# A change to a kernel

A Trainium2 kernel in raw Bass. Each change is traced through the code before it is run; then its result is given, and at the end why.

## The inputs

From the reference program:

~~~python
kernel_name = 'mk_conv_seq_d4_conv_nchw1024_f5b9f1'
~~~

The reference program's inputs, by name, type and shape:

~~~text
x: float32 [2, 1024, 64, 64]
L0_conv_w1: float32 [256, 1024, 1, 1]
L0_conv_g1: float32 [256]
L0_conv_b1: float32 [256]
L0_conv_m1: float32 [256]
L0_conv_v1: float32 [256]
L0_conv_w_off: float32 [18, 256, 3, 3]
L0_conv_b_off: float32 [18]
L0_conv_w2: float32 [256, 256, 3, 3]
L0_conv_g2: float32 [256]
L0_conv_b2: float32 [256]
L0_conv_m2: float32 [256]
L0_conv_v2: float32 [256]
L0_conv_w3: float32 [1024, 256, 1, 1]
L0_conv_g3: float32 [1024]
L0_conv_b3: float32 [1024]
L0_conv_m3: float32 [1024]
L0_conv_v3: float32 [1024]
L1_conv_w1: float32 [256, 1024, 1, 1]
L1_conv_w2: float32 [256, 256, 3, 3]
L1_conv_w3: float32 [1024, 256, 1, 1]
L1_conv_scale1: float32 [256]
L1_conv_bias1: float32 [256]
L1_conv_scale2: float32 [256]
L1_conv_bias2: float32 [256]
L1_conv_scale3: float32 [1024]
L1_conv_bias3: float32 [1024]
L2_conv_w1: float32 [256, 1024, 1, 1]
L2_conv_gn1_scale: float32 [256]
L2_conv_gn1_bias: float32 [256]
L2_conv_w_off: float32 [27, 256, 3, 3]
L2_conv_b_off: float32 [27]
L2_conv_w2: float32 [256, 256, 3, 3]
L2_conv_gn2_scale: float32 [256]
L2_conv_gn2_bias: float32 [256]
L2_conv_w3: float32 [1024, 256, 1, 1]
L2_conv_gn3_scale: float32 [1024]
L2_conv_gn3_bias: float32 [1024]
L3_conv_w_conv1: float32 [256, 1024]
L3_conv_bn1_s: float32 [256]
L3_conv_bn1_b: float32 [256]
L3_conv_wq: float32 [256, 256]
L3_conv_bnq_s: float32 [256]
L3_conv_bnq_b: float32 [256]
L3_conv_wk: float32 [256, 256]
L3_conv_bnk_s: float32 [256]
L3_conv_bnk_b: float32 [256]
L3_conv_wv: float32 [256, 256]
L3_conv_bnv_s: float32 [256]
L3_conv_bnv_b: float32 [256]
L3_conv_pos_h: float32 [256, 3, 1]
L3_conv_pos_w: float32 [256, 1, 3]
L3_conv_bnatt_s: float32 [256]
L3_conv_bnatt_b: float32 [256]
L3_conv_w_conv3: float32 [1024, 256]
L3_conv_bn3_s: float32 [1024]
L3_conv_bn3_b: float32 [1024]
~~~

## The kernel

This version passes the check below. Parts that the changes do not touch are left out, as marked.

~~~python
from contextlib import ExitStack, contextmanager
import numpy as np
import concourse.bass as bass
from concourse import mybir
ALU = mybir.AluOpType
ACT = mybir.ActivationFunctionType
AX = mybir.AxisListType
F32 = mybir.dt.float32
U32 = mybir.dt.uint32
ds = bass.ds
P = 128
NB = 2
CIN, CB = 1024, 256
KI, KB = CIN // P, CB // P
H = W = 64
FR = H + 2
PIX = H * W
TP = 512
RT = TP // W
NT = PIX // TP
SUB = TP // P
NSUB = NT * SUB
TAPS = 9
# ... lines 24 to 26 left out
HEADS, HD = 32, 8
HG = P // HD
# ... lines 29 to 32 left out
NOFF = {0: 18, 2: 27}
PARAMS = [("L0_g1", KB), ("L0_b1", KB), ("L0_m1", KB), ("L0_v1", KB),
# ... lines 35 to 43 left out
COLUMN, NPAR = {}, 0
for _name, _n in PARAMS:
# ... lines 46 to 61 stand in the diff
        sems = {}
        def sem(name):
            if name not in sems:
                sems[name] = ctx.enter_context(nc.semaphore(name))
            return sems[name]
        def settle(e):
            e.sem_inc(sem(f"settled_{e.engine.name}"), 1)
        @contextmanager
        def pairs(e, n=NT):
            settle(e)
            with e.Fori(0, n // 2) as i:
                yield i * 2
# ... lines 74 to 83 left out
        def tile_of(a, b, t):
            return a[b].rearrange("(k p) n -> p k n", p=P)[:, :, ds(t * TP, TP)]
        hp = sb("hp", [P, KB, FR, FR])
        hq = sb("hq", [P, KB, FR, FR])
# ... lines 88 to 90 left out
        woffs = sb("woffs", [P, TAPS, KB, 27])
        wqkvs = sb("wqkvs", [P, 3, KB, CB])
        X = [sb("X0", [P, KI, TP]), sb("X1", [P, KI, TP])]
        mid = sb("mid", [P, KB, TP])
        arena = sb("arena", [P, 10592])
# ... lines 96 to 108 stand in the diff
        coefw = sb("coefw", [P, 2, 4, UNITS])
        idxw = sb("idxw", [P, 2, UNITS], U32)
        stats = sb("stats", [P, KI, NT, 6])
# ... lines 112 to 118 stand in the diff
        def view(t, at, *shape):
            n = int(np.prod(shape))
            v = t[:, at:at + n]
            if len(shape) == 2:
                return v.rearrange("p (a b) -> p a b", a=shape[0])
            if len(shape) == 3:
                return v.rearrange("p (a b c) -> p a b c", a=shape[0], b=shape[1])
# ... lines 126 to 132 stand in the diff
        ring = view(arena, 0, RING, 4, CB)
        samp = view(arena, RING * 1024, 2, SUB, CB)
        sampT = view(arena, RING * 1024 + 2048, 2, KB, TP)
        qb = view(arena, 0, KB, PIX)
        lg = view(arena, 8192, SUB, KB * TAPS * HG)
        acc_v = view(arena, 8192 + 1152, KB, TP)
# ... lines 139 to 144 stand in the diff
        acc_ps = ps[:, 6:8, :].rearrange("p a (s c) -> p (a s) c", c=CB)
# ... lines 146 to 148 left out
        DER = {1: (0, KB), 2: (4, KB), 3: (8, KI)}
# ... lines 150 to 152 left out
        def inner(frame, c, t):
            return frame[:, c, ds(t * RT + 1, RT), 1:W + 1]
        def shifted(frame, c, t, tap):
            return frame[:, c, ds(t * RT + tap // 3, RT), tap % 3:tap % 3 + W]
        def rows(ap):
            return ap.rearrange("p (r w) -> p r w", w=W)
# ... lines 159 to 163 left out
        def sbias(key, m):
            s, b = SCALE_BIAS[key]
            return col(s, m), col(b, m)
        TAIL3 = {"C0": lambda m: bn0(3, m), "D": lambda m: sbias("L1_3", m),
                 "H": lambda m: sbias("bn3", m)}
# ... lines 169 to 183 stand in the diff
            sp.dma_start(tab.rearrange("(p r n) -> p r n", p=P, r=17),
                         arena[:, 0:n17].rearrange("p (a n) -> p a n", a=1).broadcast_to([P, 17, n17]))\
# ... lines 186 to 217 left out
            with sp.Fori(0, NB) as b:
                sp.dma_start(w1s[:, :, :], w1[0]).then_inc(sem("w_A"), 16)
                load_tiles(x, b, "A_ld", lambda g0, u: sp.wait_ge(sem("A_mm"), g0 * 2 + 2 * u + 6))
                sp.dma_start(woffs[:, :, :, 0:18], woff[0]).then_inc(sem("w_B0"), 16)
                sp.dma_start(w2s[:, :, :, :], w2[0]).then_inc(sem("w_C0"), 16)
                sp.dma_start(w3s[:, :, :], w3[0]).then_inc(sem("w_C0"), 16)
                sp.wait_ge(sem("A_mm"), b * (2 * NT) + 2 * NT + 4)
# ... lines 225 to 231 stand in the diff
                sp.wait_ge(sem("C0_c1"), b * (2 * NT) + 2 * NT)
                sp.dma_start(w2s[:, :, :, :], w2[1]).then_inc(sem("w_D"), 16)
                sp.dma_start(w3s[:, :, :], w3[1]).then_inc(sem("w_D"), 16)
                sp.dma_start(w1s[:, :, :], w1[2]).then_inc(sem("w_D"), 16)
# ... lines 236 to 255 left out
                        sp.wait_ge(sem("G_rs"), g0 * KI + u * KI + KI + 8)
# ... lines 257 to 261 left out
                sp.wait_ge(sem("G_rs"), b * (NT * KI) + (NT - 1) * KI + 8)
# ... lines 263 to 268 left out
        def _(pool):
# ... lines 270 to 278 left out
                    .then_inc(sem("s_inv"), 1)
# ... lines 280 to 291 stand in the diff
                for u in range(2):
                    pool.wait_ge(sem(bname + f"_st{u}"), b * (NT * 32) + NT * 32)
                with pairs(pool) as t0:
                    g0 = b * NT + t0
                    for u in range(2):
# ... lines 297 to 300 left out
                        for n in range(UNITS):
# ... lines 302 to 304 left out
                            nc.gpsimd.indirect_dma_start(
                                out=ring[:, n % RING, :, :].rearrange("p a b -> p (a b)"), out_offset=None,
                                in_=tab_rows,
# ... lines 308 to 313 stand in the diff
                gathers("C0", "B0", b)
                for i in (1, 2, 3):
# ... lines 316 to 323 left out
                    if i == 1:
# ... lines 325 to 349 stand in the diff
            pe.wait_ge(sem("s_const"), 16 * 8)
# ... lines 351 to 358 left out
            def conv3(m, bank, src):
                for c in range(KB):
# ... lines 361 to 367 stand in the diff
                        pe.wait_ge(sem(name + "_win"), g0 + u + 1)
                        pe.wait_ge(sem(name + "_tev"), g0 + u + 1)
                        for s in range(SUB):
# ... lines 371 to 388 stand in the diff
                    pe.wait_ge(sem(name + "_cmb"), g0 * UNITS + u * UNITS + 4 * k + 4 + 40)
# ... lines 390 to 394 left out
                    tr.then_inc(sem(name + "_tr"), 1)
                turn(0)
                for k in range(TAPS):
                    if k + 1 < TAPS:
                        turn(k + 1)
                    K = u * TAPS + k
                    pe.wait_ge(sem(name + "_ev"), g0 * TAPS + K + 3)
                    for c in range(KB):
                        for m in range(KB):
                            mm = pe.matmul(ps[:, 4 + m, :], w2s[:, k, c, m * P:(m + 1) * P],
# ... lines 405 to 416 stand in the diff
            def norm(i, b):
# ... lines 418 to 420 left out
                    .then_inc(sem("N_pe"), 1)
# ... lines 422 to 427 stand in the diff
                with pairs(pe) as t0:
                    g0 = b * NT + t0
                    for u in range(2):
                        pe.wait_ge(sem(f"A_ld{u}"), g0 * 8 + 16)
                        pe.wait_ge(sem("A_ev"), g0 * 2 + 2 * u + 2)
# ... lines 433 to 439 stand in the diff
                with pairs(pe) as t0:
# ... lines 441 to 450 left out
                with pairs(pe) as t0:
                    g0 = b * NT + t0
                    for u in range(2):
# ... lines 454 to 460 left out
                        mm.then_inc(sem("D_mm"), 2)
                        tail("D", g0, u, g0 * 2 + u * 2 + 4, True)
                        pe.wait_ge(sem("D_ev"), g0 * 2 + u * 2 + 2)
                        pe.wait_ge(sem("D_bs"), g0 * 2 + u * 2 + 2)
# ... lines 465 to 471 stand in the diff
                with pairs(pe) as t0:
# ... lines 473 to 485 left out
                            pe.wait_ge(sem("F_bs"), g0 * KI + u * KI + m + 1)
# ... lines 487 to 491 left out
                with pairs(pe) as t0:
                    g0 = b * NT + t0
                    for u in range(2):
# ... lines 495 to 497 left out
                        for j in range(3):
                            for m in range(KB):
# ... lines 500 to 502 left out
                                    pe.wait_ge(sem("G_vev"), g0 * 2 + u * 2 + m + 1)
# ... lines 504 to 506 left out
                                mm.then_inc(sem("G_qk"), 1)
# ... lines 508 to 548 stand in the diff
            act.wait_ge(sem("s_der"), 3)
            act.wait_ge(sem("s_pads"), 2)
            def turn_b(name, b):
# ... lines 552 to 558 stand in the diff
                                tt[:, u, 2 * i:2 * i + 2, :].rearrange("p s c -> p (s c)"),
                                ps[:, 2 * u + i, :], ACT.Copy)
                        last.then_inc(sem(name + "_tev"), 1)
            def deform(name, g0, u):
                def turned(k):
                    K = u * TAPS + k
                    act.wait_ge(sem(name + "_tr"), g0 * TAPS + K + 3)
# ... lines 566 to 570 left out
                for k in range(TAPS):
# ... lines 572 to 581 left out
# ... lines 582 to 601 stand in the diff
                    for u in range(2):
                        act.wait_ge(sem("A_mm"), g0 * 2 + 2 * u + 6)
# ... lines 604 to 612 left out
                        act.wait_ge(sem("C0_mm"), g0 * TAPS + u * TAPS + TAPS + 2)
# ... lines 614 to 647 left out
                        act.wait_ge(sem("C2_mm"), g0 * TAPS + u * TAPS + TAPS + 2)
# ... lines 649 to 665 left out
                with pairs(act) as t0:
                    g0 = b * NT + t0
                    for u in range(2):
# ... lines 669 to 674 left out
                        for j in range(2):
                            for m in range(KB):
                                act.wait_ge(sem("G_qk"), g0 * 6 + u * 6 + 2 * j + m + 1)
                                s, t = sbias(("bnq", "bnk")[j], m)
                                dst = inner(hp, m, t0 + u) if j else rows(qb[:, m, ds((t0 + u) * TP, TP)])
# ... lines 680 to 708 stand in the diff
            nc.vector.memset(arena[:, 0:TABLE // (P * 17)], 0.0).then_inc(sem("s_zero"), 1)
            nc.vector.memset(hp[:, :, :, :], 0.0).then_inc(sem("s_pads"), 1)
            nc.vector.memset(hq[:, :, :, :], 0.0).then_inc(sem("s_pads"), 1)
# ... lines 712 to 717 left out
            for i in (1, 2, 3):
# ... lines 719 to 727 left out
                nc.vector.tensor_tensor(der[:, at + n:at + 2 * n], par[:, bb:bb + n],
                                        der[:, at + n:at + 2 * n], ALU.subtract).then_inc(sem("s_der"), 1)
            for c in range(KB):
# ... lines 731 to 741 stand in the diff
# ... lines 742 to 746 left out
                dve.wait_ge(sem(name + "_of"), b * NT + NT + 2)
# ... lines 748 to 774 left out
            def offsets(name, li, n, b):
# ... lines 776 to 786 stand in the diff
                    .then_inc(sem(name + "_cst"), 1)
                dve.wait_ge(sem(name + "_cst"), g0 + u + 1)
                for n0 in range(0, UNITS, 2):
                    k = n0 // SUB
                    K = u * TAPS + k
                    for j in (1, 2, 3):
                        for n in (n0, n0 + 1):
# ... lines 794 to 802 left out
                            if j == 3 and n % SUB == 0:
                                dve.wait_ge(sem(name + "_tr"), g0 * TAPS + K + 1)
                            dst = acc_ps[:, n % 4, :] if j < 3 else samp[:, K % 2, s, :]
                            nc.vector.scalar_tensor_tensor(
                                dst, ring[:, n % RING, j, :],
# ... lines 808 to 819 stand in the diff
# ... lines 820 to 844 left out
            def tile_stats(read, banks, name, g0, t, u, n):
                for m in range(n):
# ... lines 847 to 852 stand in the diff
                with pairs(dve) as t0:
# ... lines 854 to 863 left out
                dve.wait_ge(sem("D_bs"), b * (2 * NT) + 2 * NT + 2)
# ... lines 865 to 880 left out
                dve.wait_ge(sem("F_bs"), b * (KI * NT) + KI * NT + 8)
                norm(3, b)
                dve.wait_ge(sem("N_st"), b * 3 + 3)
                with pairs(dve) as t0:
                    g0 = b * NT + t0
                    for u in range(2):
# ... lines 887 to 891 left out
                                .then_inc(sem("G_rs"), 1)
                        for m in range(KB):
                            dve.wait_ge(sem("G_qk"), g0 * 6 + u * 6 + 4 + m + 1)
                            s, t = sbias("bnv", m)
                            nc.vector.tensor_scalar(inner(hq, m, t0 + u), rows(ps[:, 6 + m, :]), s, t,
# ... lines 897 to 957 stand in the diff
    a = {k: np.asarray(v) for k, v in inputs.items()}
# ... lines 959 to 970 left out
    order0 = [2 * k for k in range(TAPS)] + [2 * k + 1 for k in range(TAPS)]
    order2 = list(range(TAPS, 2 * TAPS)) + list(range(TAPS)) + list(range(2 * TAPS, 3 * TAPS))
    par = np.concatenate([channels(a[n.replace("_", "_conv_", 1)]) for n, _ in PARAMS], axis=1)
# ... lines 974 to 980 stand in the diff
    gx = p[:, None, None] % W + tap % 3 - 1 + 0 * sub[None, :, None]
    grid = np.stack([gy, gx], axis=1).reshape(P, 2, NSUB * TAPS)
    arrays = {
# ... lines 984 to 987 left out
# ... lines 988 to 998 stand in the diff
# ... lines 999 to 1004 left out
# ... lines 1005 to 1010 stand in the diff
~~~

## The check

Each version is built for the chip and then run in the instruction-level simulator with its race detector on. The run must end, and the outputs must be finite and agree with the reference within bounds. A version can fail by a data race, a semaphore race, a deadlock, NaN or inf, wrong values, a read of memory that it has not written, or a refusal by the build. The simulator fills memory that was never written with NaN and refuses most reads of bytes that still belong to an earlier tile. The race detector takes semaphore waits and drains, with what follows from them, as order. Queue order serves between TensorE's matmuls and transposes, except in the row-tile case below; on another engine it does not order a compute instruction's write after an earlier compute instruction's read, whatever the distance. It also counts as data races, when nothing orders them, two engines on one PSUM bank and 32-partition quadrant, reads included; two matmuls from different row tiles of one tiling mode into one bank and quadrant; and two Pool instructions in which different Q7 cores both read or both write the same 16 partitions, the cores being counted from each operand's start partition. A wait on an engine's compute instruction covers its earlier compute instructions. Most reads of SBUF or PSUM bytes last written under another tensor's name are refused, padding included.

## Change 1, to the kernel above

~~~diff
--- before.py
+++ after.py
@@ -46,16 +46,16 @@
     COLUMN[_name] = (NPAR, _n)
     NPAR += _n
 PRIMED = {
-    "tensor": {"A_mm": 4, "B0_pe": 2, "B2_pe": 2, "C0_tr": 2, "C0_mm": 2, "C2_tr": 2, "C2_mm": 2,
+    "tensor": {"A_mm": 4, "B0_tr": 2, "B2_tr": 2, "C0_tr": 2, "C0_mm": 2, "C2_tr": 2, "C2_mm": 2,
                "D_c3": 8, "H_lg": 4, "H_br": 4},
     "scalar": {"A_ev": 4, "B0_tev": 2, "B2_tev": 2, "C0_ev": 2, "C2_ev": 2, "C0_h": 2, "C2_d": 2,
                "D_mid": 2, "D_ev": 2, "F_ev": 8, "G_mid": 2, "G_qev": 4, "H_mid": 2},
     "vector": {"B0_of": 2, "B2_of": 2, "C0_cmb": 40, "C2_cmb": 40, "C0_rs": 8, "C2_bs": 2,
                "D_rs": 8, "D_bs": 2, "F_bs": 8, "G_rs": 8, "G_vev": 2, "H_rs": 8, "H_pv": 4},
-    "gpsimd": {"H_ac": 4},
+    "gpsimd": {"H_ac": 2},
     "sync": {"B0_ttf": 2, "B2_ttf": 2, "F_xf": 2},
 }
-def build(nc, x, w1, w2, w3, woff, boff, wqkv, params, pos, ident_d, headsel_d, gmat_d, grid_d, out):
+def build(nc, x, w1, w2, w3, woff, boff, wqkv, params, pos, ident_d, headstrip_d, gmat_d, grid_d, out):
     with ExitStack() as ctx:
         def sb(name, shape, dt=F32):
             return ctx.enter_context(nc.sbuf_tensor(name, shape, dt))
@@ -96,13 +96,12 @@
         par = sb("par", [P, NPAR])
         der = sb("der", [P, 40])
         ident = sb("ident", [P, P])
-        headsel = sb("headsel", [P, HG])
+        headstrip = sb("headstrip", [P, 2 * P - HG])
         gmat = sb("gmat", [P, 2, P])
         grid = sb("grid", [P, 2, NSUB * TAPS])
-        boffs = sb("boffs", [P, 2, 27])
+        boffs = sb("boffs", [32, 2])
         posc = sb("posc", [P, KB, 6])
         posk = sb("posk", [P, KB, TAPS])
-        possel = sb("possel", [P, KB, TAPS, HG])
         half = sb("half", [P, 1])
         coef = sb("coef", [P, 4, NSUB * TAPS])
         idxf = sb("idxf", [P, NSUB * TAPS])
@@ -112,7 +111,7 @@
         mv = sb("mv", [P, KI, 2])
         gnt = sb("gnt", [P, 5, KI])
         gns = sb("gns", [P, 2, KI])
-        qs = sb("qs", [P, KB, TP])
+        spare = sb("spare", [P, KB, TP])
         mx = sb("mx", [P, SUB, 2 * HG])
         smx = sb("smx", [P, SUB, 2 * HG])
         rmx = sb("rmx", [P, SUB, 2 * HG])
@@ -126,7 +125,7 @@
             if len(shape) == 4:
                 return v.rearrange("p (a b c d) -> p a b c d", a=shape[0], b=shape[1], c=shape[2])
             return v
-        win = view(arena, 0, 2 * 3, KB, (RT + 2) * W)
+        win = view(arena, 0, 2, KB, TP)
         tt = view(arena, 7680, 2, SUB, CB)
         offs = view(arena, 9728, NSUB, 27)
         tmp = view(arena, 0, 9, NSUB * TAPS)
@@ -139,6 +138,7 @@
         wide = w1s[:, :, :].rearrange("p k o -> p (k o)").rearrange("p (r s c) -> p r s c", r=4, s=SUB)
         w2flat = w2s[:, :, :, :].rearrange("p a b c -> p (a b c)")
         ytile = w2flat[:, 0:KI * TP].rearrange("p (k n) -> p k n", k=KI)
+        logit = [spare[:, 0, :], spare[:, 1, :], w2flat[0:2 * HG, 8 * TP:9 * TP]]
         kprod = w2flat[:, 0:4 * TP].rearrange("p (k n) -> p k n", k=4)
         vprod = w2flat[:, 4 * TP:8 * TP].rearrange("p (k n) -> p k n", k=4)
         ps = ctx.enter_context(nc.psum_tensor("ps", [P, 8, TP], F32))
@@ -169,15 +169,27 @@
         GN = {1: (KB, 0, "L2_gn1"), 2: (KB, 0, "L2_gn2"), 3: (KI, 1, "L2_gn3")}
         GN_STEPS = 4
         COEF_STEPS = {"B0": 17, "B2": 20}
+        def taps(ap):
+            return ap.rearrange("p (k h) -> p k h", k=TAPS)
+        def taps_last(ap):
+            return ap.rearrange("p (k h) -> p h k", k=TAPS)
+        def heads(ap, s):
+            return ap[:, s, :].rearrange("p (a h) -> p a h", a=1).broadcast_to([P, TAPS, HEADS])
+        def attention(e, b, first, step):
+            first(b * NT, 0, 0)
+            with pairs(e, NT - 2) as t0:
+                for u in range(2):
+                    step(b * NT + t0 + u, t0 + u, u, True)
+            step(b * NT + (NT - 2), NT - 2, 0, True)
+            step(b * NT + (NT - 1), NT - 1, 1, False)
         block = ctx.enter_context(nc.Block())
         @block.sync
         def _(sp):
             prime(sp, "sync")
-            for dst, src in ((par[:, :], params), (ident[:, :], ident_d), (headsel[:, :], headsel_d),
+            for dst, src in ((par[:, :], params), (ident[:, :], ident_d), (headstrip[:, :], headstrip_d),
                              (gmat[:, :, :], gmat_d), (grid[:, :, :], grid_d),
                              (posc[:, :, :], pos),
-                             (boffs[:, 0, 0:18], boff[0].partition_broadcast(P)),
-                             (boffs[:, 1, 0:27], boff[2].partition_broadcast(P))):
+                             (boffs[0:18, 0:1], boff[0]), (boffs[0:27, 1:2], boff[2])):
                 sp.dma_start(dst, src).then_inc(sem("s_const"), 16)
             sp.wait_ge(sem("s_zero"), 1)
             n17 = TABLE // (P * 17)
@@ -225,7 +237,7 @@
                 sp.dma_start(w1s[:, :, :], w1[1]).then_inc(sem("w_C0"), 16)
                 sp.wait_ge(sem("s_tabz"), 16)
                 store_table("B0", b)
-                sp.wait_ge(sem("B0_pe"), b * NT + NT + 2)
+                sp.wait_ge(sem("B0_cm"), b * NT + NT)
                 sp.dma_start(woffs[:, :, :, :], woff[2]).then_inc(sem("w_B2"), 16)
                 load_tiles(x, b, "C0_ld", stored("C0_xst", "C0_c1"))
                 all_stored("C0_xst", b)
@@ -280,12 +292,9 @@
             def windows(name, frame, b):
                 with pairs(pool) as t0:
                     for u in range(2):
-                        pool.wait_ge(sem(name + "_pe"), b * NT + t0 + u + 1)
-                        for dx in range(3):
-                            for c in range(KB):
-                                last = nc.gpsimd.tensor_copy(
-                                    rows(win[:, 3 * u + dx, c, :]),
-                                    frame[:, c, ds((t0 + u) * RT, RT + 2), dx:dx + W])
+                        pool.wait_ge(sem(name + "_tr"), b * NT + t0 + u + 1)
+                        for c in range(KB):
+                            last = nc.gpsimd.tensor_copy(rows(win[:, u, c, :]), inner(frame, c, t0 + u))
                         last.then_inc(sem(name + "_win"), 1)
             def gathers(name, bname, b):
                 pool.wait_ge(sem(bname + "_ch"), b * COEF_STEPS[bname] + COEF_STEPS[bname])
@@ -308,6 +317,21 @@
                                 in_offset=bass.IndirectOffsetOnAxis(
                                     ap=idxw[:, u, s * TAPS + k:s * TAPS + k + 1], axis=1))\
                                 .then_inc(sem(name + f"_g{n % RING}"), 16)
+            def first(g, t, u):
+                for s in range(SUB):
+                    pool.wait_ge(sem("H_rc"), g * 4 + s + 1)
+                    nc.gpsimd.tensor_tensor(taps(lg[:, s, :]), taps(lg[:, s, :]), heads(rmx, s), ALU.mult)\
+                        .then_inc(sem("H_at"), 1)
+            def step(g, t, u, more):
+                for k in range(1, TAPS):
+                    for c in range(KB):
+                        i = (k - 1) * KB + c
+                        pool.wait_ge(sem("H_pv"), g * 18 + k * KB + c + 1 + 4)
+                        pool.wait_ge(sem("H_ac"), g * 16 + i + 1 + 2)
+                        nc.gpsimd.tensor_tensor(acc_v[:, c, :], acc_v[:, c, :],
+                                                vprod[:, i % 4, :], ALU.add).then_inc(sem("H_ac"), 1)
+                if more:
+                    first(g + 1, t + 1, 1 - u)
             with pool.Fori(0, NB) as b:
                 pool.wait_ge(sem("A_ev"), b * (2 * NT) + 2 * NT + 4)
                 windows("B0", hp, b)
@@ -325,25 +349,7 @@
                         pool.wait_ge(sem("N1_ok"), b + 1)
                 pool.wait_ge(sem("G_qev"), b * (4 * NT) + 4 * NT + 4)
                 pool.wait_ge(sem("G_vev"), b * (2 * NT) + 2 * NT + 2)
-                with pairs(pool) as t0:
-                    g0 = b * NT + t0
-                    for u in range(2):
-                        t, pj = t0 + u, 0
-                        pool.wait_ge(sem("H_qs"), g0 + u + 1)
-                        for j in range(KB * TAPS):
-                            if j % 3 != 2:
-                                continue
-                            c, k = divmod(j, TAPS)
-                            pool.wait_ge(sem("H_lg"), g0 * 18 + u * 18 + j + 1)
-                            nc.gpsimd.tensor_tensor(rows(kprod[:, (u * 18 + j) % 4, :]), shifted(hp, c, t, k),
-                                                    rows(qs[:, c, :]), ALU.mult).then_inc(sem("H_pp"), 1)
-                        for c in range(KB):
-                            for k in range(1, TAPS):
-                                i = c * (TAPS - 1) + k - 1
-                                pool.wait_ge(sem("H_pv"), g0 * 18 + u * 18 + c * TAPS + k + 5)
-                                pool.wait_ge(sem("H_ac"), g0 * 16 + u * 16 + i + 4)
-                                nc.gpsimd.tensor_tensor(acc_v[:, c, :], acc_v[:, c, :],
-                                                        vprod[:, i % 4, :], ALU.add).then_inc(sem("H_ac"), 1)
+                attention(pool, b, first, step)
         @block.tensor
         def _(pe):
             prime(pe, "tensor")
@@ -361,7 +367,14 @@
                     mm = pe.matmul(ps[:, bank, :], w3s[:, c, m * P:(m + 1) * P], src(c),
                                    start=(c == 0), stop=(c == KB - 1))
                 return mm
-            def phase_b(name, n, b):
+            def phase_b(name, frame, n, b):
+                def turn_offsets(g0, u):
+                    pe.wait_ge(sem(name + "_ot"), g0 + u + 1)
+                    pe.wait_ge(sem(name + "_of"), g0 + u + 1)
+                    for s in range(SUB):
+                        tr = pe.transpose(ps[:, 6 + u, s * 32:s * 32 + n],
+                                          spare[0:n, u, s * P:(s + 1) * P], ident[0:n, 0:n])
+                    tr.then_inc(sem(name + "_pe"), 1)
                 with pairs(pe) as t0:
                     g0 = b * NT + t0
                     for u in range(2):
@@ -371,18 +384,17 @@
                             for c in range(KB):
                                 tr = pe.transpose(
                                     ps[:, 2 * u + s // 2, (s % 2) * CB + c * P:(s % 2) * CB + (c + 1) * P],
-                                    win[:, 3 * u + 1, c, (1 + 2 * s) * W:(3 + 2 * s) * W], ident[:, :])
+                                    win[:, u, c, s * P:(s + 1) * P], ident[:, :])
                         tr.then_inc(sem(name + "_tr"), 1)
-                        pe.wait_ge(sem(name + "_of"), g0 + u + 1)
-                        for s in range(SUB):
-                            for k in range(TAPS):
-                                for c in range(KB):
-                                    mm = pe.matmul(
-                                        ps[:, 4 + u, s * 32:s * 32 + n],
-                                        win[:, 3 * u + k % 3, c, (2 * s + k // 3) * W:(2 * s + k // 3 + 2) * W],
-                                        woffs[:, k, c, 0:n], start=(k == 0 and c == 0),
-                                        stop=(k == TAPS - 1 and c == KB - 1))
-                        mm.then_inc(sem(name + "_pe"), 1)
+                        if u == 1:
+                            turn_offsets(g0, 0)
+                        for k in range(TAPS):
+                            for c in range(KB):
+                                mm = pe.matmul(ps[0:n, 4 + u, :], woffs[:, k, c, 0:n],
+                                               shifted(frame, c, t0 + u, k), start=(k == 0 and c == 0),
+                                               stop=(k == TAPS - 1 and c == KB - 1))
+                        mm.then_inc(sem(name + "_cm"), 1)
+                    turn_offsets(g0, 1)
             def deform(name, g0, u):
                 def turn(k):
                     K = u * TAPS + k
@@ -405,12 +417,12 @@
                                            sampT[:, K % 2, c, :], start=(k == 0 and c == 0),
                                            stop=(k == TAPS - 1 and c == KB - 1))
                     mm.then_inc(sem(name + "_mm"), 1)
-            def tail(name, g0, u, mid_count, banks_busy):
+            def tail(name, g0, u, mid_count, banks_busy, banks=(0, 1, 2, 3)):
                 pe.wait_ge(sem(name + "_mid"), mid_count)
                 for m in range(KI):
                     if m >= 4 or banks_busy:
                         pe.wait_ge(sem(name + "_rs"), g0 * KI + u * KI + m + 5)
-                    conv3(m, m % 4, lambda c: mid[:, c, :]).then_inc(sem(name + "_c3"), 1)
+                    conv3(m, banks[m % 4], lambda c: mid[:, c, :]).then_inc(sem(name + "_c3"), 1)
             def next_conv1(name, g0, u, bank):
                 conv1(X[u], bank, lambda k: pe.wait_ge(sem(name + "_xo"), g0 * KI + u * KI + k + 1))\
                     .then_inc(sem(name + "_c1"), 2)
@@ -422,6 +434,43 @@
                 pe.wait_ge(sem("N_sp"), b * 3 + i)
                 pe.matmul(ps[:, 1, 0:n], gmat[:, which, :], gnt[:, 0, 0:n], start=True, stop=True)\
                     .then_inc(sem("N_pe"), 1)
+            def logits(g, u, j):
+                k, c = divmod(j, KB)
+                m = 2 * HG if k == TAPS - 1 else P
+                at = P - HG - (k % 4) * 2 * HG - c * HG
+                if j == 0:
+                    pe.wait_ge(sem("H_sub"), g * 4)
+                pe.wait_ge(sem("H_pd"), g * 18 + j + 1)
+                pe.matmul(ps[0:m, k // 4, :], headstrip[:, at:at + m], kprod[:, (u * 18 + j) % 4, :],
+                          start=(k % 4 == 0 and c == 0), stop=(c == KB - 1 and (k % 4 == 3 or k == TAPS - 1)))\
+                    .then_inc(sem("H_lg"), 1)
+            def turn_logits(g):
+                pe.wait_ge(sem("H_lt"), g * 3 + 3)
+                for s in range(SUB):
+                    for i in range(3):
+                        m = P if i < 2 else 2 * HG
+                        tr = pe.transpose(ps[:, s, i * P:i * P + m], logit[i][0:m, s * P:(s + 1) * P],
+                                          ident[0:m, 0:m])
+                    tr.then_inc(sem("H_px"), 1)
+            def first(g, t, u):
+                for j in range(KB * TAPS):
+                    logits(g, u, j)
+                turn_logits(g)
+            def step(g, t, u, more):
+                pe.wait_ge(sem("H_rs"), g * KI + 8)
+                for j in range(KB * TAPS):
+                    if more:
+                        logits(g + 1, 1 - u, j)
+                    J = u * 18 + j
+                    pe.wait_ge(sem("H_wd"), g * 18 + j + 1)
+                    pe.wait_ge(sem("H_pv"), g * 18 + j + 1)
+                    for s in range(SUB):
+                        tr = pe.transpose(ps[:, 4 + J % 4, s * P:(s + 1) * P],
+                                          wide[:, J % 4, s, :], ident[:, :])
+                    tr.then_inc(sem("H_br"), 1)
+                if more:
+                    turn_logits(g + 1)
+                tail("H", g, 0, g * 2 + 4, False, (4, 5, 6, 7))
             with pe.Fori(0, NB) as b:
                 pe.wait_ge(sem("w_A"), b * 16 + 16)
                 pe.wait_ge(sem("H_rs"), b * (NT * KI) + 8)
@@ -433,7 +482,7 @@
                         conv1(X[u], 2 * u).then_inc(sem("A_mm"), 2)
                 pe.wait_ge(sem("w_B0"), b * 16 + 16)
                 pe.wait_ge(sem("A_ev"), b * (2 * NT) + 2 * NT + 4)
-                phase_b("B0", NOFF[0], b)
+                phase_b("B0", hp, NOFF[0], b)
                 pe.wait_ge(sem("w_C0"), b * 48 + 48)
                 pe.wait_ge(sem("B0_tev"), b * NT + NT + 2)
                 pe.wait_ge(sem("B0_of"), b * NT + NT + 2)
@@ -465,7 +514,7 @@
                         next_conv1("D", g0, u, 6)
                 norm(1, b)
                 pe.wait_ge(sem("w_B2"), b * 16 + 16)
-                phase_b("B2", NOFF[2], b)
+                phase_b("B2", hq, NOFF[2], b)
                 pe.wait_ge(sem("w_C2"), b * 16 + 16)
                 pe.wait_ge(sem("B2_tev"), b * NT + NT + 2)
                 pe.wait_ge(sem("B2_of"), b * NT + NT + 2)
@@ -508,41 +557,7 @@
                 pe.wait_ge(sem("w_H"), b * 16 + 16)
                 pe.wait_ge(sem("G_qev"), b * (4 * NT) + 4 * NT + 4)
                 pe.wait_ge(sem("G_vev"), b * (2 * NT) + 2 * NT + 2)
-                pe.wait_ge(sem("s_possel"), KB * TAPS)
-                with pairs(pe) as t0:
-                    g0 = b * NT + t0
-                    for u in range(2):
-                        pe.wait_ge(sem("H_qs"), g0 + u + 1)
-                        pe.wait_ge(sem("H_rs"), g0 * KI + u * KI + 8)
-                        for c in range(KB):
-                            for s in range(SUB):
-                                pe.matmul(ps[:, s, c * TAPS * HG:(c + 1) * TAPS * HG],
-                                          qs[:, c, s * P:(s + 1) * P],
-                                          possel[:, c, :, :].rearrange("p k h -> p (k h)"),
-                                          start=(c == 0), stop=False, skip_group_check=True)
-                        pd = pp = 0
-                        for j in range(KB * TAPS):
-                            if j % 3 == 2:
-                                pp += 1
-                                pe.wait_ge(sem("H_pp"), g0 * 6 + u * 6 + pp)
-                            else:
-                                pd += 1
-                                pe.wait_ge(sem("H_pd"), g0 * 12 + u * 12 + pd)
-                            for s in range(SUB):
-                                mm = pe.matmul(ps[:, s, j * HG:(j + 1) * HG],
-                                               kprod[:, (u * 18 + j) % 4, s * P:(s + 1) * P],
-                                               headsel[:, :], start=False, stop=(j == KB * TAPS - 1),
-                                               skip_group_check=True)
-                            mm.then_inc(sem("H_lg"), 1)
-                        for j in range(KB * TAPS):
-                            J = u * 18 + j
-                            pe.wait_ge(sem("H_wd"), g0 * 18 + J + 1)
-                            pe.wait_ge(sem("H_pv"), g0 * 18 + J + 1)
-                            for s in range(SUB):
-                                tr = pe.transpose(ps[:, 4 + J % 4, s * P:(s + 1) * P],
-                                                  wide[:, J % 4, s, :], ident[:, :])
-                            tr.then_inc(sem("H_br"), 1)
-                        tail("H", g0, u, g0 * 2 + u * 2 + 4, False)
+                attention(pe, b, first, step)
         @block.scalar
         def _(act):
             prime(act, "scalar")
@@ -552,7 +567,7 @@
                 with pairs(act) as t0:
                     g0 = b * NT + t0
                     for u in range(2):
-                        act.wait_ge(sem(name + "_tr"), g0 + u + 1)
+                        act.wait_ge(sem(name + "_tr"), g0 + u + 3)
                         act.wait_ge(sem(name + "_ttf"), g0 + u + 1)
                         for i in range(2):
                             last = nc.scalar.activation(
@@ -582,20 +597,54 @@
                     if k:
                         turned(k - 1)
                 turned(TAPS - 1)
-            def finish(name, g0, u, dst, b, t):
+            def finish(name, g0, u, dst, b, t, buf=None):
+                X_ = X[u if buf is None else buf]
                 for m in range(KI):
                     act.wait_ge(sem(name + "_rs"), g0 * KI + u * KI + m + 9)
                     bias = TAIL3[name](m)[1] if name != "G" else gns[:, 1, m:m + 1]
-                    nc.scalar.activation(X[u][:, m, :], X[u][:, m, :], ACT.Relu, bias=bias)\
+                    nc.scalar.activation(X_[:, m, :], X_[:, m, :], ACT.Relu, bias=bias)\
                         .then_inc(sem(name + "_xo"), 1)
                 act.wait_ge(sem(name + "_xo"), g0 * KI + u * KI + KI)
-                act.dma_start(tile_of(dst, b, t), X[u][:, :, :]).then_inc(sem(name + f"_xst{u}"), 16)
+                act.dma_start(tile_of(dst, b, t), X_[:, :, :])\
+                    .then_inc(sem(name + f"_xst{u if buf is None else buf}"), 16)
             def normalise(i, frame, b):
                 act.wait_ge(sem("N_st"), b * 3 + i)
                 for c in range(KB):
                     last = nc.scalar.activation(frame[:, c, 1:H + 1, 1:W + 1], frame[:, c, 1:H + 1, 1:W + 1],
                                                 ACT.Relu, bias=gns[:, 1, c:c + 1], scale=gns[:, 0, c:c + 1])
                 last.then_inc(sem(f"N{i}_ok"), 1)
+            def keep_logits(g, i):
+                act.wait_ge(sem("H_lg"), g * 18 + min(8 * i + 8, 18) + 4)
+                m = P if i < 2 else 2 * HG
+                nc.scalar.activation(logit[i], ps[0:m, i, :], ACT.Copy).then_inc(sem("H_lt"), 1)
+            def exps(g):
+                for s in range(SUB):
+                    act.wait_ge(sem("H_sub"), g * 4 + s + 1)
+                    nc.scalar.activation(lg[:, s, :], lg[:, s, :], ACT.Exp).then_inc(sem("H_ex"), 1)
+            def first(g, t, u, b):
+                for i in range(3):
+                    keep_logits(g, i)
+                exps(g)
+            def step(g, t, u, more, b):
+                act.wait_ge(sem("H_at"), g * 4 + 4)
+                for j in range(KB * TAPS):
+                    act.wait_ge(sem("H_br"), g * 18 + j + 1)
+                    nc.scalar.activation(
+                        wide[:, (u * 18 + j) % 4, :, :].rearrange("p s (h d) -> p s h d", d=HD),
+                        lg[:, :, j * HG:(j + 1) * HG].rearrange("p s (h a) -> p s h a", a=1)
+                        .broadcast_to([P, SUB, HG, HD]), ACT.Copy).then_inc(sem("H_wd"), 1)
+                    if more and j in (9, 17):
+                        keep_logits(g + 1, j // 9 - 1)
+                if more:
+                    keep_logits(g + 1, 2)
+                for c in range(KB):
+                    act.wait_ge(sem("H_ac"), g * 16 + 14 + c + 1 + 2)
+                    s, t_ = sbias("bnatt", c)
+                    nc.scalar.activation(mid[:, c, :], acc_v[:, c, :], ACT.Relu, bias=t_, scale=s)\
+                        .then_inc(sem("H_mid"), 1)
+                if more:
+                    exps(g + 1)
+                finish("H", g, 0, out, b, t, u)
             with act.Fori(0, NB) as b:
                 with pairs(act) as t0:
                     g0 = b * NT + t0
@@ -680,29 +729,7 @@
                                 nc.scalar.activation(dst, rows(ps[:, 2 + 2 * j + m, :]), ACT.Relu,
                                                      bias=t, scale=s).then_inc(sem("G_qev"), 1)
                 act.wait_ge(sem("G_qev"), b * (4 * NT) + 4 * NT + 4)
-                with pairs(act) as t0:
-                    g0 = b * NT + t0
-                    for u in range(2):
-                        act.wait_ge(sem("H_lg"), g0 * 18 + u * 18 + 4)
-                        nc.scalar.activation(qs[:, :, :], qb[:, :, ds((t0 + u) * TP, TP)], ACT.Copy)\
-                            .then_inc(sem("H_qs"), 1)
-                        for s in range(SUB):
-                            act.wait_ge(sem("H_sub"), g0 * 4 + u * 4 + s + 1)
-                            nc.scalar.activation(lg[:, s, :], lg[:, s, :], ACT.Exp).then_inc(sem("H_ex"), 1)
-                        act.wait_ge(sem("H_at"), g0 * 4 + u * 4 + 4)
-                        for j in range(KB * TAPS):
-                            J = u * 18 + j
-                            act.wait_ge(sem("H_br"), g0 * 18 + J + 1)
-                            nc.scalar.activation(
-                                wide[:, J % 4, :, :].rearrange("p s (h d) -> p s h d", d=HD),
-                                lg[:, :, j * HG:(j + 1) * HG].rearrange("p s (h a) -> p s h a", a=1)
-                                .broadcast_to([P, SUB, HG, HD]), ACT.Copy).then_inc(sem("H_wd"), 1)
-                        for c in range(KB):
-                            act.wait_ge(sem("H_ac"), g0 * 16 + u * 16 + 8 * c + 8 + 4)
-                            s, t = sbias("bnatt", c)
-                            nc.scalar.activation(mid[:, c, :], acc_v[:, c, :], ACT.Relu, bias=t, scale=s)\
-                                .then_inc(sem("H_mid"), 1)
-                        finish("H", g0, u, out, b, t0 + u)
+                attention(act, b, lambda g, t, u: first(g, t, u, b), lambda g, t, u, more: step(g, t, u, more, b))
         @block.vector
         def _(dve):
             prime(dve, "vector")
@@ -731,11 +758,6 @@
                 for i in range(3):
                     nc.vector.tensor_scalar(posk[:, c, 3 * i:3 * i + 3], posc[:, c, 3:6],
                                             posc[:, c, i:i + 1], None, ALU.add).then_inc(sem("s_posk"), 1)
-            dve.wait_ge(sem("s_posk"), 3 * KB)
-            for c in range(KB):
-                for k in range(TAPS):
-                    nc.vector.tensor_scalar(possel[:, c, k, :], headsel[:, :], posk[:, c, k:k + 1], None,
-                                            ALU.mult).then_inc(sem("s_possel"), 1)
             def coefficients(name, n, b):
                 count = [0]
                 def link(ins):
@@ -776,11 +798,13 @@
                 with pairs(dve) as t0:
                     g0 = b * NT + t0
                     for u in range(2):
-                        dve.wait_ge(sem(name + "_pe"), g0 + u + 3)
-                        nc.vector.tensor_tensor(
+                        dve.wait_ge(sem(name + "_cm"), g0 + u + 1)
+                        nc.vector.tensor_scalar(spare[0:n, u, :], ps[0:n, 4 + u, :], boffs[0:n, li:li + 1],
+                                                None, ALU.add).then_inc(sem(name + "_ot"), 1)
+                        dve.wait_ge(sem(name + "_pe"), g0 + u + 1)
+                        nc.vector.tensor_copy(
                             offs[:, ds((t0 + u) * SUB, SUB), 0:n],
-                            ps[:, 4 + u, 0:SUB * 32].rearrange("p (s n) -> p s n", n=32)[:, :, 0:n],
-                            boffs[:, li:li + 1, 0:n].broadcast_to([P, SUB, n]), ALU.add)\
+                            ps[:, 6 + u, 0:SUB * 32].rearrange("p (s n) -> p s n", n=32)[:, :, 0:n])\
                             .then_inc(sem(name + "_of"), 1)
             def deform(name, bname, g0, t, u):
                 nc.vector.tensor_copy(coefw[:, u, :, :], coef[:, :, ds(t * UNITS, UNITS)])\
@@ -808,12 +832,16 @@
                                 coefw[:, u, j, s * TAPS + k:s * TAPS + k + 1], acc_ps[:, n % 4, :],
                                 ALU.mult, ALU.add)\
                                 .then_inc(sem(name + ("_ch2" if j < 3 else "_cmb")), 1)
-            def residual(name, g0, u):
-                dve.wait_ge(sem(name + f"_ld{u}"), g0 * 8 + 16)
-                for m in range(KI):
+            def residual(name, g0, u, ms=range(KI), buf=None):
+                X_, bank = (X[u], 0) if buf is None else (X[buf], 4)
+                if ms[0] == 0 and buf is None:
+                    dve.wait_ge(sem(name + f"_ld{u}"), g0 * 8 + 16)
+                elif ms[0] == 0:
+                    dve.wait_ge(sem(name + f"_ld{buf}"), (g0 - buf) * 8 + 16)
+                for m in ms:
                     dve.wait_ge(sem(name + "_c3"), g0 * KI + u * KI + m + 1 + (8 if name == "D" else 0))
-                    nc.vector.scalar_tensor_tensor(X[u][:, m, :], ps[:, m % 4, :], TAIL3[name](m)[0],
-                                                   X[u][:, m, :], ALU.mult, ALU.add)\
+                    nc.vector.scalar_tensor_tensor(X_[:, m, :], ps[:, bank + m % 4, :], TAIL3[name](m)[0],
+                                                   X_[:, m, :], ALU.mult, ALU.add)\
                         .then_inc(sem(name + "_rs"), 1)
             def norm(i, b):
                 n, _, params_of = GN[i]
@@ -847,6 +875,58 @@
                     dve.wait_ge(sem(read), (g0 + u) * n + m + 1 + PRIMED["scalar"][read])
                     nc.vector.bn_stats(stats[:, m, ds(t, 1), :].rearrange("p a s -> p (a s)"),
                                        ps[:, banks + m, :]).then_inc(sem(name + "_bs"), 1)
+            def product(g, t, u, j):
+                k, c = divmod(j, KB)
+                dve.wait_ge(sem("H_lg"), g * 18 + j + 1)
+                nc.vector.scalar_tensor_tensor(
+                    rows(kprod[:, (u * 18 + j) % 4, :]), shifted(hp, c, t, k), posk[:, c, k:k + 1],
+                    rows(qb[:, c, ds(t * TP, TP)]), ALU.add, ALU.mult).then_inc(sem("H_pd"), 1)
+            def weigh(g, t, u, j):
+                k, c = divmod(j, KB)
+                dve.wait_ge(sem("H_br"), g * 18 + j + 1 + 4)
+                if k == 0:
+                    dve.wait_ge(sem("H_mid"), g * 2 + c + 1)
+                    dst = acc_v[:, c, :]
+                else:
+                    i = (k - 1) * KB + c
+                    dve.wait_ge(sem("H_ac"), g * 16 + max(i - 3, 0) + 2)
+                    dst = vprod[:, i % 4, :]
+                nc.vector.tensor_tensor(rows(dst), rows(ps[:, 4 + (u * 18 + j) % 4, :]),
+                                        shifted(hq, c, t, k), ALU.mult).then_inc(sem("H_pv"), 1)
+            def less_max(g):
+                for s in range(SUB):
+                    dve.wait_ge(sem("H_px"), g * 4 + s + 1)
+                    nc.vector.tensor_reduce(mx[:, s, :], taps_last(ps[:, s, 0:TAPS * HEADS]), AX.X, ALU.max)\
+                        .then_inc(sem("H_ch"), 1)
+                for s in range(SUB):
+                    dve.wait_ge(sem("H_ch"), g * 8 + s + 1)
+                    nc.vector.tensor_tensor(taps(lg[:, s, :]), taps(ps[:, s, 0:TAPS * HEADS]),
+                                            heads(mx, s), ALU.subtract).then_inc(sem("H_sub"), 1)
+            def sums(g):
+                for s in range(SUB):
+                    dve.wait_ge(sem("H_ex"), g * 4 + s + 1)
+                    nc.vector.tensor_reduce(smx[:, s, :], taps_last(lg[:, s, :]), AX.X, ALU.add)\
+                        .then_inc(sem("H_ch"), 1)
+                for s in range(SUB):
+                    dve.wait_ge(sem("H_ch"), g * 8 + 4 + s + 1)
+                    nc.vector.reciprocal(rmx[:, s, :], smx[:, s, :]).then_inc(sem("H_rc"), 1)
+            def first(g, t, u):
+                for j in range(KB * TAPS):
+                    product(g, t, u, j)
+                less_max(g)
+                sums(g)
+            def step(g, t, u, more):
+                for j in range(KB * TAPS + 1):
+                    if more and j < KB * TAPS:
+                        product(g + 1, t + 1, 1 - u, j)
+                    if j:
+                        weigh(g, t, u, j - 1)
+                if more:
+                    less_max(g + 1)
+                residual("H", g, 0, range(0, 4), u)
+                if more:
+                    sums(g + 1)
+                residual("H", g, 0, range(4, KI), u)
             with dve.Fori(0, NB) as b:
                 offsets("B0", 0, NOFF[0], b)
                 coefficients("B0", NOFF[0], b)
@@ -897,61 +977,7 @@
                                                     ALU.mult, ALU.add).then_inc(sem("G_vev"), 1)
                 dve.wait_ge(sem("G_qev"), b * (4 * NT) + 4 * NT + 4)
                 dve.wait_ge(sem("G_vev"), b * (2 * NT) + 2 * NT + 2)
-                with pairs(dve) as t0:
-                    g0 = b * NT + t0
-                    for u in range(2):
-                        t = t0 + u
-                        dve.wait_ge(sem("H_qs"), g0 + u + 1)
-                        for j in range(KB * TAPS):
-                            if j % 3 == 2:
-                                continue
-                            c, k = divmod(j, TAPS)
-                            dve.wait_ge(sem("H_lg"), g0 * 18 + u * 18 + j + 1)
-                            nc.vector.tensor_tensor(rows(kprod[:, (u * 18 + j) % 4, :]), shifted(hp, c, t, k),
-                                                    rows(qs[:, c, :]), ALU.mult).then_inc(sem("H_pd"), 1)
-                        def taps_last(ap):
-                            return ap.rearrange("p (c k h) -> p c h k", c=KB, k=TAPS)
-                        def heads(ap, s):
-                            return ap[:, s, :].rearrange("p (c a h) -> p c a h", c=KB, a=1)\
-                                .broadcast_to([P, KB, TAPS, HG])
-                        def taps(ap):
-                            return ap.rearrange("p (c k h) -> p c k h", c=KB, k=TAPS)
-                        c12 = g0 * 12 + u * 12
-                        dve.wait_ge(sem("H_lg"), g0 * 18 + u * 18 + 22)
-                        for s in range(SUB):
-                            nc.vector.tensor_reduce(mx[:, s, :].rearrange("p (c h) -> p c h", c=KB),
-                                                    taps_last(ps[:, s, 0:KB * TAPS * HG]), AX.X, ALU.max)\
-                                .then_inc(sem("H_ch"), 1)
-                        for s in range(SUB):
-                            dve.wait_ge(sem("H_ch"), c12 + s + 1)
-                            nc.vector.tensor_tensor(taps(lg[:, s, :]), taps(ps[:, s, 0:KB * TAPS * HG]),
-                                                    heads(mx, s), ALU.subtract).then_inc(sem("H_sub"), 1)
-                        for s in range(SUB):
-                            dve.wait_ge(sem("H_ex"), g0 * 4 + u * 4 + s + 1)
-                            nc.vector.tensor_reduce(smx[:, s, :].rearrange("p (c h) -> p c h", c=KB),
-                                                    taps_last(lg[:, s, :]), AX.X, ALU.add)\
-                                .then_inc(sem("H_ch"), 1)
-                        for s in range(SUB):
-                            dve.wait_ge(sem("H_ch"), c12 + 4 + s + 1)
-                            nc.vector.reciprocal(rmx[:, s, :], smx[:, s, :]).then_inc(sem("H_ch"), 1)
-                        for s in range(SUB):
-                            dve.wait_ge(sem("H_ch"), c12 + 8 + s + 1)
-                            nc.vector.tensor_tensor(taps(lg[:, s, :]), taps(lg[:, s, :]), heads(rmx, s),
-                                                    ALU.mult).then_inc(sem("H_at"), 1)
-                        for j in range(KB * TAPS):
-                            c, k = divmod(j, TAPS)
-                            J = u * 18 + j
-                            dve.wait_ge(sem("H_br"), g0 * 18 + J + 5)
-                            if k == 0:
-                                dve.wait_ge(sem("H_mid"), g0 * 2 + u * 2 + c + 1)
-                                dst = acc_v[:, c, :]
-                            else:
-                                i = c * (TAPS - 1) + k - 1
-                                dve.wait_ge(sem("H_ac"), g0 * 16 + u * 16 + i + 1)
-                                dst = vprod[:, i % 4, :]
-                            nc.vector.tensor_tensor(rows(dst), rows(ps[:, 4 + J % 4, :]),
-                                                    shifted(hq, c, t, k), ALU.mult).then_inc(sem("H_pv"), 1)
-                        residual("H", g0, u)
+                attention(dve, b, first, step)
 def kernel(**inputs):
     import concourse.bacc as bacc
     from concourse.bass_utils import run_bass_kernel_spmd
@@ -974,7 +1000,8 @@
     pos = np.concatenate([a["L3_conv_pos_h"].reshape(KB, P, 3), a["L3_conv_pos_w"].reshape(KB, P, 3)],
                          axis=2).transpose(1, 0, 2)
     p = np.arange(P)
-    headsel = (p[:, None] // HD == np.arange(HG)[None]).astype(np.float32)
+    headstrip = np.zeros((P, 2 * P - HG), np.float32)
+    headstrip[p, P - HG + p // HD] = 1
     gmat = np.stack([(p[:, None] // n == p[None] // n) / n for n in (CB // 32, CIN // 32)], axis=1)
     sub, tap = np.arange(NSUB), np.arange(TAPS)
     gy = 2 * sub[None, :, None] + p[:, None, None] // W + tap // 3 - 1
@@ -988,11 +1015,11 @@
         "w3_0": conv3_w(a["L0_conv_w3"]), "w3_1": conv3_w(a["L1_conv_w3"]),
         "w3_2": conv3_w(a["L2_conv_w3"]), "w3_3": conv3_w(a["L3_conv_w_conv3"]),
         "woff_0": conv2_w(a["L0_conv_w_off"], order0), "woff_2": conv2_w(a["L2_conv_w_off"], order2),
-        "boff_0": a["L0_conv_b_off"][order0], "boff_2": a["L2_conv_b_off"][order2],
+        "boff_0": a["L0_conv_b_off"][order0][:, None], "boff_2": a["L2_conv_b_off"][order2][:, None],
         "wqkv": np.stack([a["L3_conv_" + n].reshape(CB, KB, P).transpose(2, 1, 0) for n in ("wq", "wk", "wv")],
                          axis=1),
         "params": par, "pos": pos,
-        "ident": np.eye(P, dtype=np.float32), "headsel": headsel,
+        "ident": np.eye(P, dtype=np.float32), "headstrip": headstrip,
         "gmat": gmat.astype(np.float32), "grid": grid.astype(np.float32),
     }
     nc = bacc.Bacc("TRN2", target_bir_lowering=False, num_devices=1)
@@ -1005,6 +1032,6 @@
     build(nc, ap["x"], [ap[f"w1_{i}"] for i in range(4)], [ap[f"w2_{i}"] for i in range(3)],
           [ap[f"w3_{i}"] for i in range(4)], {0: ap["woff_0"], 2: ap["woff_2"]},
           {0: ap["boff_0"], 2: ap["boff_2"]}, ap["wqkv"], ap["params"], ap["pos"], ap["ident"],
-          ap["headsel"], ap["gmat"], ap["grid"], out)
+          ap["headstrip"], ap["gmat"], ap["grid"], out)
     got = run_bass_kernel_spmd(nc, [feed], core_ids=[0])
     return got.results[0]["out_0"].reshape(NB, CIN, H, W)
~~~

### Trace

1. The diff, hunk by hunk.
- `PRIMED`: `B0_pe`/`B2_pe` give way to `B0_tr`/`B2_tr` at 2; `H_ac` goes from 4 to 2.
- Buffers: `headsel` becomes `headstrip` [128,240]; `boffs` becomes [32,2]; `possel` goes; `qs` becomes `spare`; `win` shrinks to two slots; `logit` views are added on `spare` and the tail of `w2flat`.
- Helpers `taps`, `heads` and `attention` (first, 3 pairs of steps, two last steps).
- Sync: new constants; `woffs` reload waits on `B0_cm`.
- Pool: one window copy per channel block; new attention `first`/`step`.
- TensorE: `phase_b` convolves straight from the frame into banks 4+u and transposes the offsets into banks 6+u; `logits`, `turn_logits`, and a tail on banks 4..7.
- ScalarE: `turn_b` count +3, `finish` with `buf`, `keep_logits`, `exps`, new `step`.
- VectorE: `offsets` in two instructions, `residual` with ranges, `product`, `weigh`, `less_max`, `sums`; `possel` and the `s_posk` wait are removed.
- Host: `headstrip`, bias columns, argument names.

2. Constants. `pe.wait_ge(sem("s_const"), 16 * 8)` needs eight DMAs. The list has par, ident, headstrip, gmat, grid, posc and two boffs, which is eight. The bias destinations have 18 and 27 partitions out of 32, and the host supplies `[:, None]` columns. Shapes agree.

3. Does the window ring protect its slots? Pool waits `_tr >= g+1` before writing slot g%2. With 2 primed, that is the transpose of tile g-2. ScalarE waits g+3, the transpose of tile g itself. For g=0 these are 1 and 3, for g=7 they are 8 and 10. Both counts match the new priming.

4. Offsets path. TensorE writes bank 4+u, increments `_cm` (unprimed), and VectorE waits g+1, writes `spare[0:n, u, :]` and increments `_ot`. `turn_offsets` waits `_ot >= g+1` and `_of >= g+1`; `_of` has 2 primed, so bank 6+u was emptied for tile g-2. Then `_pe`, now unprimed, is awaited at g+1. Before tile 2 reuses bank 4, `turn_offsets(g0, 1)` has waited for `_ot` 2. VectorE reuses `spare` slot 0 only after its own earlier wait on `_pe` for tile 0. The ring closes.

5. Does the convolution read an unfinished frame? TensorE waits `_win`, which Pool gives after waiting `A_ev` or `N1_ok` for the full frame. The borders are zeroed under `s_pads`. For `woffs`, the sync wait at `b*NT + NT` on `_cm` is the last convolution of B0. Nothing is open there.

6. With `dve.wait_ge(sem("s_posk"), 3 * KB)` gone, is `posk` safe in `product`? The writes are early VectorE instructions; the same engine later waits on its own completions such as `B0_cst`, and a wait on an engine's compute instruction covers its earlier compute instructions. The order holds.

7. Logits. `headstrip` starts at 112 - 32(k%4) - 16c: 112 for j=0, 0 for k=3, c=1; for k=8 it is 112 and 96 with m=32. All slices fit in 240. `start` occurs once per bank, at k%4=0, c=0, and later matmuls add, as the Trainium skill's PSUM page describes. `logit[2]` covers columns 4096..4607 of the 4608 in `w2s`, disjoint from `kprod` and `vprod`. `product` j waits `H_lg >= 18g+j+1`; with 4 primed this frees the slot of j-4. `keep_logits` thresholds are 12, 20 and 22 for g=0, the ends of the three banks.

8. First softmax, g=0. `H_px` 1..4 leads to `H_ch` 1..4, `H_sub` 1..4, `H_ex` 1..4, `H_ch` 5..8, `H_rc` 1..4. Pool's `first` multiplies four times and gives `H_at` 4. ScalarE's `step` passes `H_at >= 4`, so the weighting starts.

9. `weigh`, g=0. j=0 and 1 go to `acc_v` after `H_mid` 1 and 2 (2 primed through `H_mid`). From j=2, i=j-2 and the wait is `g * 16 + max(i - 3, 0) + 2`: value 2 for i=0..3, then 3 for i=4. Slot i%4 at i=4 needs the Pool add 0, which with 2 primed is exactly count 3. ScalarE waits `14 + c + 1 + 2`, that is 17 and 18, the completions of adds 14 and 15 over a prime of 2. Both consumers therefore agree that add i raises the count to i+3.

10. What does Pool wait for before add i? The line is `pool.wait_ge(sem("H_ac"), g * 16 + i + 1 + 2)`. At g=0, i=0 it asks for 3. The count at that moment is 2, from `"gpsimd": {"H_ac": 2}`. The next increment comes from `.then_inc(sem("H_ac"), 1)` on the very add behind this wait. In the removed code the prime was 4 and the wait `i + 4`, met at i=0 by the prime alone. The new threshold at i=0 is one above the prime.

11. Could another increment supply it? Pool's `first` increments `H_at`. The body of `prime` is left out; its meaning is taken from the old counts, where 4 primed fits every wait. For i=15 the wait would be 18, again the result of that same add, so the fault is on every trip.

12. Consequence. `H_pv` reaches 10 (4 primed plus j=0..5), and VectorE at i=4 waits `H_ac >= 3`. ScalarE can run on only until TensorE stops: TensorE at j=6 waits `H_pv >= 7`, later ones up to j=9 pass, and j=10 waits 11. ScalarE then lacks `H_br`. Pool, VectorE, TensorE and ScalarE all stand still in the first attention tile of image 0.

13. Remaining places, briefly. Banks 4..7 in the H tail are written after `H_mid >= 2g+4`, which stands behind all of `H_pv`; the next step waits `H_rs >= 8g+8`. `less_max(g+1)` rewrites `lg` after every `H_br` of tile g, given only once `H_wd` is in. No conflict shows there, and most of it is never reached.

14. Weighing. The phases before attention carry matching counts and no race was found in them. The self-wait in Pool's `step` is certain on every schedule and is met at g=0, i=0. The forecast is a run that stops with the engines waiting on `H_ac`.

Verdict before the run: it deadlocks (chance of passing: 3 in 100).

### Result

The version deadlocked.

~~~text
DeadlockException: Deadlock detected!
simulate(): machine quiescent with 11 timeline(s) still parked — deadlock:
  Core 0: PL waits for an instruction of its own.
  The program has branches, so an instruction said to be still to come may never run.
  Core 0: PL is stuck at I-1899 (TensorTensor, kernel.py:331): H_ac (Sem151) is 2 and must be >= 3. PL I-1899 (TensorTensor, kernel.py:331) would add 1, but PL is stuck at it; 63 more instructions would add to it.
  Core 0: SP is stuck at I-12475 (FusedRegOps, just before kernel.py:205): H_xst0 (Sem149) is 0 and must be >= 16. ACT I-7782 (DMACopy, kernel.py:608) would add 16, but comes 44 instructions after I-7682, where ACT is stuck; 1 more instruction would add to it.
  Core 0: ACT is stuck at I-7682 (Activation, kernel.py:632): H_br (Sem193) is 12 and must be >= 13. PE I-4984 (Matmult, kernel.py:468) adds 1 on each pass of its loop, and PE is stuck in that loop at I-5072; 71 more instructions would add to it.
  Core 0: PE is stuck at I-5072 (Matmult, kernel.py:444): H_pd (Sem229) is 26 and must be >= 27. DVE I-10904 (TensorScalarPtr, kernel.py:881) adds 1 on each pass of its loop, and DVE is stuck in that loop at I-12838; 71 more instructions would add to it.
  Core 0: DVE is stuck at I-12838 (FusedRegOps, just before kernel.py:894): H_ac (
~~~

## Trying a fix

Steps 10 and 11 found this fault. PL at I-1899 has H_ac at 2, needs 3, and would itself add 1. Alternating halves need only add i-2, thus `g * 16 + i + 1` with 2 primed. Other printed H_ac waits fit; the DVE line is cut.

~~~diff
--- before.py
+++ after.py
@@ -328,5 +328,5 @@
                         i = (k - 1) * KB + c
                         pool.wait_ge(sem("H_pv"), g * 18 + k * KB + c + 1 + 4)
-                        pool.wait_ge(sem("H_ac"), g * 16 + i + 1 + 2)
+                        pool.wait_ge(sem("H_ac"), g * 16 + i + 1)
                         nc.gpsimd.tensor_tensor(acc_v[:, c, :], acc_v[:, c, :],
                                                 vprod[:, i % 4, :], ALU.add).then_inc(sem("H_ac"), 1)
~~~

Before add i the count can reach 16g + i + 2, so the new wait is always reachable, and it still covers add i-2, the last writer of the same half of `acc_v`. Add i-1 works on the other half and another `vprod` slot. The `H_ac` waits of VectorE and ScalarE stay exact. The risk is a second fault in the later attention steps, which the stopped run never reached; their printed counts agree. Chance of passing: 82 in 100.

The patched version gave wrong values.

~~~text
output 0 (2, 1024, 64, 64): relative error 1.223e-01 (under 2e-2 is asked for); farthest at (0, 292, 58, 26): 4.879263401031494 for 7.032936096191406
~~~

### A second try, on top of the first

The first fault is gone, as the run now ends, and a second one that it hid shows in output 0. ScalarE's new `step` calls `keep_logits(g + 1, j // 9 - 1)` at j = 9 and j = 17. Both 9 // 9 and 17 // 9 are 1, so both calls copy bank 0, and the call after the loop copies bank 2. `H_lt` still rises by 3, so `turn_logits` proceeds and transposes `logit[1]` as `first` left it: taps 4 to 7 of tiles 1 to 7 take the logits of that image's tile 0. Row 58 of the farthest element lies in tile 7. The repair must make the index 0 at j = 9 and 1 at j = 17; `j // 8 - 1` does so and leaves the places of the copies unchanged.

~~~diff
--- before.py
+++ after.py
@@ -635,5 +635,5 @@
                         .broadcast_to([P, SUB, HG, HD]), ACT.Copy).then_inc(sem("H_wd"), 1)
                     if more and j in (9, 17):
-                        keep_logits(g + 1, j // 9 - 1)
+                        keep_logits(g + 1, j // 8 - 1)
                 if more:
                     keep_logits(g + 1, 2)
~~~

Each of the three logit banks is now copied once per tile, and `H_lt` keeps its count. The copy of bank 1 waits for logits 15 of the next tile, which TensorE issues before it needs `H_wd` 16, already given when ScalarE stands after j = 17, so no circular wait arises. `turn_logits` still waits for all three copies. The remaining risk is a further value fault in a left-out line. Chance of passing: 93 in 100.

The patched version passed the check.

The run confirms the two patches together (the patched version was not run on a chip). They cure both faults: the first keeps the order between adds i-2 and i, the second refreshes `logit[1]`. The index was not run without the smaller threshold. Nothing of the change is given up. "the last writer of the same half" is false for i = 0 and 1: there VectorE's k = 0 product wrote it last, which the `H_pv` wait covers.

## Why change 1 failed

The deciding rule is arithmetic in the code: a wait must be reachable without the increment of the instruction that it holds back. Before the change the larger prime met it. A chip would hang too, since the hang page of the Trainium skill names unsatisfiable semaphore waits as a cause. The second rule: a count shows how many copies ran, not which banks they read; `first`, which runs only for tile 0 of each image, kept all three.

The trace in hindsight. Steps 10 and 11 decided the deadlock. Step 11 assumed the left-out body of `prime`; the message's count of 2 settles it.

Step 12 is false in "later ones up to j=9 pass, and j=10 waits 11": TensorE completes transposes j=0..7 and stops before those of j=8, at `logits` of tile 1, with `H_pd` 26 against 27.

Step 6 misnames its wait: VectorE's `deform` builds the name from the same `name` as `_cmb`, which is primed as `C0_cmb` and `C2_cmb`, so the waits are on `C0_cst` and `C2_cst`, not `B0_cst`; the order that it draws stands.

Step 13 gives `H_rs >= 8g+8` for the next step; that is the wait of step g itself, and step g+1 waits for 8g+16. The order holds, but the brief look missed the bank index in ScalarE's `step`. Step 7 checked the `keep_logits` thresholds at g=0, where `first` passes every i.

To carry over. When a primed count or its wait offset is changed, compare each wait, from its first trip on, with the increments that can arrive without passing it: where every instruction that increments the semaphore stands behind the wait, the threshold of the first trip must not exceed the prime. When index arithmetic picks buffers inside a loop, evaluate it for every listed trip.
